# A change to a kernel

A Trainium2 kernel in raw Bass for eight cores. Each change is traced through the code before it is run; then its result is given, and at the end why.

## The inputs

From the reference program:

~~~python
kernel_name = 'mk_prb_d1_jaxref_1024_a71427'
def setup_inputs(seed: int = 0):
    np.random.seed(seed)
    _w = jnp.asarray
    def _L0_attn_setup():
        import jax, jax.numpy as jnp
        import numpy as np
        H = 1024
        NH = 16
        HD = H // NH
        key = jax.random.key(seed)
        ks = jax.random.split(key, 9)
        s = 0.02
        return {'hidden_states': jax.random.normal(ks[0], (2, 2048, H), dtype=jnp.float32), 'Wq': jax.random.normal(ks[1], (H, H), dtype=jnp.float32) * s, 'bq': jnp.zeros((H,), dtype=jnp.float32), 'Wk': jax.random.normal(ks[2], (H, H), dtype=jnp.float32) * s, 'bk': jnp.zeros((H,), dtype=jnp.float32), 'Wv': jax.random.normal(ks[3], (H, H), dtype=jnp.float32) * s, 'bv': jnp.zeros((H,), dtype=jnp.float32), 'Wo': jax.random.normal(ks[4], (H, H), dtype=jnp.float32) * s, 'bo': jnp.zeros((H,), dtype=jnp.float32)}
    _L0_attn_in = _L0_attn_setup()
    def _L0_ffn_setup():
        import jax, jax.numpy as jnp
        import numpy as np
        B, N, D = (4, 2048, 1024)
        SPARSITY = 0.01
        key = jax.random.key(seed)
        k1, k2, k3 = jax.random.split(key, 3)
        x = jax.random.normal(k1, (B, N, D), dtype=jnp.float32)
        spatial = jax.random.normal(k2, (D, D), dtype=jnp.float32) * 0.02
        freq = jnp.fft.fft(spatial, axis=-1)
        k = int(D * SPARSITY)
        mag = jnp.abs(freq)
        kth = jax.lax.top_k(mag, k)[0][:, -1:]
        w_sparse = jnp.where(mag >= kth, freq, 0.0 + 0j)
        bias = jax.random.normal(k3, (D,), dtype=jnp.float32) * 0.01
        return {'x': x, 'w_freq_real': jnp.real(w_sparse).astype(jnp.float32), 'w_freq_imag': jnp.imag(w_sparse).astype(jnp.float32), 'bias': bias}
    _L0_ffn_in = _L0_ffn_setup()
    _d = {
        "L0_attn_hidden_states": _L0_attn_in["hidden_states"],
        "L0_attn_Wq": _L0_attn_in["Wq"],
        "L0_attn_bq": _L0_attn_in["bq"],
        "L0_attn_Wk": _L0_attn_in["Wk"],
        "L0_attn_bk": _L0_attn_in["bk"],
        "L0_attn_Wv": _L0_attn_in["Wv"],
        "L0_attn_bv": _L0_attn_in["bv"],
        "L0_attn_Wo": _L0_attn_in["Wo"],
        "L0_attn_bo": _L0_attn_in["bo"],
        "L0_ffn_w_freq_real": _L0_ffn_in["w_freq_real"],
        "L0_ffn_w_freq_imag": _L0_ffn_in["w_freq_imag"],
        "L0_ffn_bias": _L0_ffn_in["bias"],
    }
    _x0 = _d["L0_attn_hidden_states"]
    _d["L0_attn_hidden_states"] = jax.random.normal(jax.random.fold_in(jax.random.key(seed), 1), (8, 4096, 1024), dtype=_x0.dtype)
    del _x0
    return _d
~~~

## The kernel

This version passes the check below. Parts that the changes do not touch are left out, as marked.

~~~python
import contextlib
import numpy as np
import concourse.bass as bass
import concourse.mybir as mybir
from concourse.bass_utils import run_bass_kernel_spmd
F32 = mybir.dt.float32
F16 = mybir.dt.float16
AF = mybir.ActivationFunctionType
ALU = mybir.AluOpType
T = 4096
D = 1024
NPAIR = 8
NG = 64
NST = 16
NSTEP = NG * NST
NTT = T // 128
NP = 5
LN64 = float(np.log(64.0))
SLOTS_A_STEP = 2.6
SLOTS_LAST = 3.0
CREDIT_MAX = 3.5
CHORE_A_STEP = 0.7
FIRST_F = 20
def pair_of(g):
    return g // 8
def d1_kinds(cp):
    return [("D1", cp + 2 * c, a) for a in range(8) for c in range(2)]
def d2_kinds(r):
    return [("D2", r, b, pp) for b in range(2) for pp in range(2)]
class Plan:
    def __init__(self):
        self.jobs = []
# ... lines 33 to 40 left out
        self.con_ord = {}
        self.where = {}
        self.bank = {}
        self.before = {}
        self.last_bank = 1
        self.holder = [None, None]
        self._build()
    @staticmethod
    def n_slots(kind):
        return {"V": 16, "F": 9, "D1": 4, "D2": 8}.get(kind[0], 8)
    @staticmethod
    def cost(kind):
        return 0.5 if kind[0] in ("V", "D2") else 1.0
    def _begin(self, kind):
        self.jobs.append(kind)
        j = len(self.jobs) - 1
        self.where[kind] = j
        self.bank[j] = 1 - self.last_bank
        if kind[0] != "Z":
            self.last_bank = self.bank[j]
        self.before[j] = self.holder[self.bank[j]]
        self.holder[self.bank[j]] = j
        return j
    def _end(self, j):
        if self.jobs[j][0] != "Z":
            self.fil_ord[j] = len(self.fil_ord)
        self.con_ord[j] = len(self.con_ord)
    def _build(self):
# ... lines 69 to 78 left out
        for cp in range(2):
# ... lines 80 to 84 left out
        back = dft + [("V", 1, b) for b in range(16)]
        back += [("F", r) for r in range(FIRST_F)]
        back += [("V", 2, b) for b in range(16)]
        back += [("F", r) for r in range(FIRST_F, 64)]
        back += [("V", 3, b) for b in range(16)]
        first = []
        ended_at, chore_at = {}, {}
        now, at, credit, time = None, 0, 0.0, 0.0
        def job_ready(kind, s):
            if kind[0] == "D1":
                cp = kind[1] % 2
                return chore_at.get(("U", cp, kind[2], 5 if cp else 3), s) < s
            if kind[0] == "D2":
                return chore_at.get(("W", kind[1], 9), s) < s
            return True
        def chore_ready(c, s):
            if c[0] == "U":
                if c[2] >= 2:
                    need = [("D1", c[1], c[2] - 2), ("D1", c[1] + 2, c[2] - 2)]
                else:
                    need = d1_kinds(0)[-4:] if c[1] else []
            else:
                need = d1_kinds(c[1] % 2)
                if c[1] >= 2:
                    need = need + d2_kinds(c[1] - 2)
                elif c[1] == 1:
                    need = need + d2_kinds(2)
            return all(ended_at.get(k, s) < s for k in need)
        for s in range(NSTEP):
            g, d = divmod(s, NST)
            p, qs = divmod(g, 8)
            if d == 0:
                if g + 2 < NG:
                    first.append(("Q", g + 2))
                if p < 7:
                    first.append(("K", p + 1, qs))
            if p == 7 and qs >= 1 and d == 4:
                back += [("O", 8 * (qs - 1) + i) for i in range(8)]
            if s >= NST - 1:
                credit = min(credit + (SLOTS_LAST if p == 7 else SLOTS_A_STEP), CREDIT_MAX)
                time = min(time + CHORE_A_STEP, 1.5)
            mine = []
            while todo and chore_ready(todo[0], s) and time > 0.0:
                c = todo.pop(0)
                time -= 0.7 if c[0] == "W" and c[2] < 6 else 0.42
                chore_at[c] = s
                self.chore_ord[c] = len(self.chore_ord)
                mine.append(c)
            self.chores.append(mine)
            here, ended = [], []
            while now is not None or first or back:
                if now is None:
                    pick = first or back
                    if not job_ready(pick[0], s):
                        break
                    now, at = self._begin(pick.pop(0)), 0
                kind = self.jobs[now]
                if credit < self.cost(kind):
                    break
                credit -= self.cost(kind)
                here.append((now, at))
                at += 1
                if at == self.n_slots(kind):
                    self._end(now)
                    ended.append(now)
                    ended_at[kind] = s
                    now = None
            self.slots.append(here)
            self.done.append(ended)
            if d == 0 and g >= 1:
                self.z_at[s] = self._begin(("Z", g - 1))
                self._end(self.z_at[s])
        assert not todo
        assert now is None or self.jobs[now][0] == "O"
        self.open_at_end = (now, at)
        self.z_last = self._begin(("Z", NG - 1))
        self._end(self.z_last)
        if now is not None:
            self._end(now)
            self.tail.append(now)
        for kind in back + [("O", 56 + i) for i in range(8)]:
            j = self._begin(kind)
            self._end(j)
            self.tail.append(j)
        self.ended_at = ended_at
        for g in range(2, NG):
            assert ended_at[("Q", g)] < NST * g - 2
        for p in range(1, 8):
            assert ended_at[("K", p, 7)] < 8 * NST * p - 2
        for v in range(1, 4):
            assert ended_at[("V", v, 15)] < 16 * NST * v - 2
def build_nc():
    plan = Plan()
    jobs = plan.jobs
    nc = bass.Bass("TRN2", target_bir_lowering=False)
    x_d = nc.dram_tensor("x", [T, D], F32, kind="ExternalInput").ap()
    wq_d = nc.dram_tensor("wq", [128, 8, 1024], F32, kind="ExternalInput").ap()
    wk_d = nc.dram_tensor("wk", [128, 8, 1024], F32, kind="ExternalInput").ap()
    wv_d = nc.dram_tensor("wv", [128, 4, 2048], F32, kind="ExternalInput").ap()
    wo_d = nc.dram_tensor("wo", [128, 8, 1024], F32, kind="ExternalInput").ap()
    bqk_d = nc.dram_tensor("bqkT", [128, 16], F32, kind="ExternalInput").ap()
    bo_d = nc.dram_tensor("bo_row", [1, D], F32, kind="ExternalInput").ap()
    fb_d = nc.dram_tensor("fb_row", [1, D], F32, kind="ExternalInput").ap()
    bv_d = nc.dram_tensor("bv_row", [4, 512], F32, kind="ExternalInput").ap()
    wr_d = nc.dram_tensor("wr", [128, 8, 1024], F32, kind="ExternalInput").ap()
    wi_d = nc.dram_tensor("wi", [128, 8, 1024], F32, kind="ExternalInput").ap()
    tw_d = nc.dram_tensor("twid", [128, 6144], F16, kind="ExternalInput").ap()
    ident_d = nc.dram_tensor("ident", [128, 128], F16, kind="ExternalInput").ap()
    eb_d = nc.dram_tensor("eb", [128, 128], F16, kind="ExternalInput").ap()
    one_d = nc.dram_tensor("ones", [128, 64], F16, kind="ExternalInput").ap()
    out_d = nc.dram_tensor("out", [T, D], F32, kind="ExternalOutput").ap()
    part_d = nc.dram_tensor("part_scr", [64, 128, 512], F32, kind="Internal").ap()
    def sb(name, cols, dt=F16):
        return nc.alloc_sbuf_tensor(name, [128, cols], dt).ap()
    XNT = sb("xnt", 8 * T)
    SL = sb("slots", 9 * 4096)
    KB = sb("kbuf", 2 * 4096)
    QB = sb("qbuf", 3 * 512)
    PB = sb("pbuf", NP * 2048)
    PSB = sb("psum_p", 2 * 2048)
    WKB = sb("wkb", 2 * 1024)
    WQB = sb("wqb", 2 * 1024)
    WVB = sb("wvb", 2048)
    XH = sb("xh", 3 * 512, F32)
    RT = sb("rt", 512, F32)
    R16 = sb("r16", 16, F32)
    BVB = sb("bvb", 512)
    BZ = sb("bz", 1024)
    EB = sb("ebt", 128)
    ID = sb("identt", 128)
    ONE = sb("onest", 64)
    BQK = sb("bqkt", 16, F32)
    ST = sb("st", 2 * 12, F32)
    MV = sb("mv", 8 * 2, F32)
    LNV = sb("lnv", 8, F32)
    RSTD = sb("rstd", 8, F32)
    EPSB = sb("epsb", 1, F32)
    def slot(i):
        return SL[:, i * 4096:(i + 1) * 4096]
    def ot(p):
        return slot(8 if p == 0 else p - 1)
    def pbuf(s):
        return PB[:, (s % NP) * 2048:(s % NP + 1) * 2048]
    def psb(g):
        return PSB[:, (g % 2) * 2048:(g % 2 + 1) * 2048]
    def qbuf(g):
        return QB[:, (g % 3) * 512:(g % 3 + 1) * 512]
    def kbuf(p):
        return KB[:, (p % 2) * 4096:(p % 2 + 1) * 4096]
    def xh(r):
        return XH[:, (r % 3) * 512:(r % 3 + 1) * 512]
    MM = SL[:, 6 * 4096:8 * 4096]
    GB = SL[:, 2 * 4096:4 * 4096]
    TMP = SL[:, 4 * 4096:4 * 4096 + 2048]
    TW = SL[:, 4 * 4096 + 2048:6 * 4096]
    WS = WVB.rearrange("p (m q c) -> p m q c", m=2, q=4)
    xh16 = XH.bitcast(F16)
    EO = [xh16[:, i * 512:(i + 1) * 512] for i in range(2)]
    UB = xh16[:, 1024:3072]
    x_a = SL[:, 2 * 4096:5 * 4096].bitcast(F32)
    XT = [x_a[:, i * 1024:(i + 1) * 1024] for i in range(6)]
    XN = [SL[:, 5 * 4096 + i * 1024:5 * 4096 + (i + 1) * 1024] for i in range(4)]
    def ub(c, a):
        return UB[:, ((a % 2) * 2 + c) * 512:((a % 2) * 2 + c + 1) * 512]
    def tw(r, cc):
        return TW[:, (2 * r + cc) * 768:(2 * r + cc + 1) * 768]
    def gq(c, q):
        return GB[:, c * 4096 + q * 1024:c * 4096 + (q + 1) * 1024]
    def vq(c, rho):
        return {0: gq(c, 0), 1: TMP[:, 0:1024], 2: gq(c, 1), 3: TMP[:, 1024:2048]}[rho]
    def part(ap, m):
        return ap.rearrange("p (c m k) -> p m c k", c=2, m=2)[:, m]
    ps = [nc.alloc_psum_tensor(f"pS{i}", [128, 1024], F32).ap() for i in range(2)]
    po = [nc.alloc_psum_tensor(f"pO{i}", [128, 512], F32).ap() for i in range(2)]
    pf = [nc.alloc_psum_tensor(f"pF{i}", [128, 512], F32).ap() for i in range(2)]
    ptr = po[1].bitcast(F16)
    with contextlib.ExitStack() as stack:
        def sem(name):
            return stack.enter_context(nc.semaphore(name))
        s_con = sem("consts_in")
        s_tw = sem("twiddles_in")
        s_x = [sem(f"x_in{i}") for i in range(6)]
        s_w = sem("wf_in")
        s_wk = [sem(f"wk_in{i}") for i in range(2)]
        s_wq = [sem(f"wq_in{i}") for i in range(2)]
        s_wv = sem("wv_in")
        s_wo = sem("wo_in")
        s_hl = [sem(f"half_in{i}") for i in range(3)]
        s_hs = [sem(f"half_out{i}") for i in range(3)]
        s_ms = sem("memsets")
        s_st = sem("stats")
        s_rs = sem("rstd")
        s_xn = sem("xn")
        s_tp = sem("transposed")
        s_xt = sem("xnt")
        s_dft = sem("dft_sums")
        s_id = sem("identity_in")
# ... lines 282 to 287 left out
        s_nrm = sem("norm")
        s_fil = sem("filler")
        s_con2 = sem("consumed")
        blk = stack.enter_context(nc.Block())
        def adds_at(s):
            g, d = divmod(s, NST)
            return g * (NST - 1) + max(d, 1)
        @blk.tensor
        def _(te):
            def transposes(t):
                te.wait_ge(s_xn, t + 1)
                if t >= 1:
                    te.wait_ge(s_xt, t)
                for j in range(8):
                    at = 512 * (j % 2) + j // 2
                    last = te.transpose(ptr[:, j * 128:(j + 1) * 128],
                                        XN[t % 4][:, at:at + 509:4], ID)
                last.then_inc(s_tp, 1)
            def filler(j, i):
                kind = jobs[j]
                b = pf[plan.bank[j]]
                if i == 0 and plan.before[j] is not None:
                    te.wait_ge(s_con2, plan.con_ord[plan.before[j]] + 1)
                end = i == plan.n_slots(kind) - 1
                if kind[0] == "K":
# ... lines 313 to 334 left out
                elif kind[0] == "F":
                    t, h = divmod(kind[1], 2)
                    if i == 0 and kind[1] == 0:
                        te.wait_ge(s_con2, plan.con_ord[plan.where[("D2", 3, 1, 1)]] + 1)
                    if i < 8:
                        mm = te.matmul(b, XNT[:, i * T + t * 128:i * T + (t + 1) * 128],
# ... lines 341 to 353 left out
                elif kind[0] == "D2":
# ... lines 355 to 360 left out
                    col = cc * 512 + m * 256 + nb * 128
                    mm = te.matmul(b[:, h * 256:(h + 1) * 256], v[:, col:col + 128],
                                   tw(2 * pp + h, cc)[:, m * 256:(m + 1) * 256],
                                   start=(i2 == 0), stop=(i2 == 3), skip_group_check=True)
                else:
                    t, h = divmod(kind[1], 2)
                    if i == 0:
                        te.wait_ge(s_wo, 16)
                        te.wait_ge(s_nrm, 3 * (57 + t // 4))
                    mm = te.matmul(b, ot(i)[:, t * 128:(t + 1) * 128],
                                   XNT[:, i * T + h * 512:i * T + (h + 1) * 512],
                                   start=(i == 0), stop=end)
                if end:
                    mm.then_inc(s_fil, 1)
            def scores(u):
                g, kc = divmod(u, 32)
                p = pair_of(g)
                if kc == 0:
                    te.wait_ge(s_con2, plan.con_ord[plan.where[("Q", g)]] + 1)
                    if g % 8 == 0 and g > 0:
                        te.wait_ge(s_con2, plan.con_ord[plan.where[("K", p, 7)]] + 1)
                if g == 0 and kc % 4 == 0:
                    te.wait_ge(s_con2, plan.con_ord[plan.where[("K", 0, kc // 4)]] + 1)
                if u >= 2:
                    te.wait_ge(s_ex, u - 1)
# ... lines 386 to 390 left out
            def values(u):
                g, kc = divmod(u, 32)
                p = pair_of(g)
                if kc == 0:
                    if g >= 2:
                        te.wait_ge(s_nrm, 3 * (g - 1))
                    if g % 16 == 0 and g > 0:
                        te.wait_ge(s_con2, plan.con_ord[plan.where[("V", p // 2, 15)]] + 1)
                    if g == 1:
                        te.wait_ge(s_xt, NTT)
                if g == 0 and kc % 2 == 0:
                    te.wait_ge(s_con2, plan.con_ord[plan.where[("V", 0, kc // 2)]] + 1)
                v, b = slot(p)[:, kc * 128:(kc + 1) * 128], po[g % 2]
                e = pbuf(u // 2)[:, (u % 2) * 1024:(u % 2 + 1) * 1024]
                te.matmul(b[0:64, :], v[:, 0:64], e[:, 0:512], start=(kc == 0), stop=(kc == 31),
                          skip_group_check=True)
                mm = te.matmul(b[64:128, :], v[:, 64:128], e[:, 512:1024], start=(kc == 0),
                               stop=(kc == 31), tile_position=(0, 64), skip_group_check=True)
                if u % 2 == 1:
                    mm.then_inc(s_pv, 1)
            def sums(j):
                g = jobs[j][1]
                b, e = pf[plan.bank[j]], psb(g)
                te.wait_ge(s_con2, plan.con_ord[plan.before[j]] + 1)
                te.wait_ge(s_add, adds_at(NST * g + NST - 1))
                te.matmul(b[0:64, :], ONE, e[:, 0:512], start=True, stop=False, skip_group_check=True)
                te.matmul(b[64:128, :], ONE, e[:, 512:1024], start=True, stop=False,
                          tile_position=(0, 64), skip_group_check=True)
                te.matmul(b[0:64, :], ONE, e[:, 1024:1536], start=False, stop=True,
                          skip_group_check=True)
                te.matmul(b[64:128, :], ONE, e[:, 1536:2048], start=False, stop=True,
                          tile_position=(0, 64), skip_group_check=True).then_inc(s_z, 1)
# ... lines 423 to 437 left out
            for t in range(4):
                transposes(t)
            te.wait_ge(s_con, 3 * 16)
            te.wait_ge(s_bz, 2 * 16)
            for b in range(8):
# ... lines 443 to 457 left out
            for s in range(15, NSTEP):
                step(s)
            now, at = plan.open_at_end
            sums(plan.z_last)
            for j in plan.tail:
                for i in range(at if j == now else 0, 8):
                    filler(j, i)
        @blk.scalar
        def _(sc):
            sc.dma_start(out=ID, in_=ident_d).then_inc(s_id, 16)
            sc.dma_start(out=EB, in_=eb_d).then_inc(s_con, 16)
            sc.dma_start(out=ONE, in_=one_d).then_inc(s_con, 16)
            sc.dma_start(out=BQK, in_=bqk_d).then_inc(s_con, 16)
            def rstd(t):
                c = t % 8
                sc.wait_ge(s_st, 3 * (t + 1))
                sc.activation(LNV[:, c:c + 1], MV[:, 2 * c + 1:2 * c + 2], AF.Ln,
                              bias=EPSB).then_inc(s_rs, 1)
                sc.wait_ge(s_rs, 2 * t + 1)
                if t >= 8:
                    sc.wait_ge(s_xn, t - 7)
                sc.activation(RSTD[:, c:c + 1], LNV[:, c:c + 1], AF.Exp,
                              scale=-0.5).then_inc(s_rs, 1)
            def exps(u):
                s = u // 2
                if u % 2 == 0 and s >= NP:
                    sc.wait_ge(s_pv, s - NP + 1)
                    sc.wait_ge(s_add, adds_at(s - NP))
                sc.wait_ge(s_sc, u + 1)
                sc.activation(pbuf(s)[:, (u % 2) * 1024:(u % 2 + 1) * 1024], ps[u % 2], AF.Exp,
                              bias=-LN64, scale=0.125).then_inc(s_ex, 1)
            sc.wait_ge(s_ms, 2)
            rstd(0)
            rstd(1)
            for t in range(NTT):
                if t + 2 < NTT:
                    rstd(t + 2)
                sc.wait_ge(s_tp, t + 1)
                sc.activation(XNT.rearrange("p (j t) -> p j t", j=8)[:, :, t * 128:(t + 1) * 128],
                              ptr.rearrange("p (j t) -> p j t", j=8),
                              AF.Copy).then_inc(s_xt, 1)
                if t % 4 == 3:
                    exps(t - 3)
                    exps(t - 2)
                elif t % 4 == 0 and t >= 4:
                    exps(t - 2)
                    exps(t - 1)
            for u in range(30, 2 * NSTEP):
                exps(u)
        @blk.vector
        def _(v):
            v.memset(BZ, 0.0).then_inc(s_ms, 1)
            v.memset(EPSB, 1e-5).then_inc(s_ms, 1)
            def stats(t):
                x, c = XT[t % 6], t % 8
                v.wait_ge(s_x[t % 6], (t // 6 + 1) * 16)
                o = ST[:, (t % 2) * 12:(t % 2 + 1) * 12]
                v.bn_stats(o[:, 0:6], x[:, 0:512]).then_inc(s_st, 1)
                v.bn_stats(o[:, 6:12], x[:, 512:1024]).then_inc(s_st, 1)
                v.wait_ge(s_st, 3 * t + 2)
                if t >= 8:
                    v.wait_ge(s_xn, t - 7)
                v.bn_aggr(MV[:, 2 * c:2 * c + 2], o).then_inc(s_st, 1)
            def consume(j):
                kind, b = jobs[j], pf[plan.bank[j]]
                v.wait_ge(s_fil, plan.fil_ord[j] + 1)
                if kind[0] == "K":
                    p, tb = kind[1:]
                    op = v.tensor_scalar(kbuf(p)[:, tb * 512:(tb + 1) * 512], b,
                                         BQK[:, 8 + p:9 + p], None, ALU.add)
                elif kind[0] == "Q":
                    p = kind[1] // 8
                    op = v.tensor_scalar(qbuf(kind[1]), b, BQK[:, p:p + 1], None, ALU.add)
                elif kind[0] == "V":
                    g2, tt = kind[1:]
                    dst = SL[:, 2 * g2 * 4096:(2 * g2 + 2) * 4096].rearrange(
                        "p (r k c) -> p k r c", r=2, k=32)[:, 2 * tt:2 * tt + 2]
                    op = v.tensor_tensor(dst, b.rearrange("p (k r c) -> p k r c", k=2, r=2),
                                         BVB.rearrange("p (k r c) -> p k r c", k=2, r=2), ALU.add)
                elif kind[0] == "D1":
                    r, a = kind[1:]
                    q, cc = divmod(a, 2)
                    op = v.tensor_copy(gq(r // 2, q)[:, cc * 512:(cc + 1) * 512], b)
                elif kind[0] == "D2":
                    r, nb, pp = kind[1:]
                    jm = 2 * r + nb
                    dst = MM[:, jm * 1024:(jm + 1) * 1024].rearrange(
                        "p (k r) -> p r k", r=4)[:, 2 * pp:2 * pp + 2]
                    op = v.tensor_scalar_mul(dst, b.rearrange("p (r k) -> p r k", r=2), 1.0 / D)
                else:
                    r = kind[1] + (64 if kind[0] == "O" else 0)
                    v.wait_ge(s_hl[r % 3], (r // 3 + 1) * 16)
                    op = v.tensor_tensor(xh(r), b, xh(r), ALU.add)
                op.then_inc(s_con2, 1)
            def chore(c):
                n = plan.chore_ord[c]
                if n >= 1:
                    v.wait_ge(s_dft, n)
                if c[0] == "U":
                    cp, a, i = c[1:]
                    if i == 0:
                        v.wait_ge(s_w, 32 * (8 * cp + a + 1))
                    if i < 2:
                        if i == 0 and (cp or a >= 2):
                            prev = ("D1", cp + 2, a - 2) if a >= 2 else ("D1", 2, 6 + a)
                            v.wait_ge(s_fil, plan.fil_ord[plan.where[prev]] + 1)
                        op = v.tensor_tensor(EO[i].rearrange("p (m c) -> p m c", m=2),
                                             WS[:, :, i], WS[:, :, i + 2],
                                             ALU.subtract if cp else ALU.add)
                    elif cp == 0:
                        op = v.tensor_tensor(ub(i - 2, a), EO[0], EO[1],
                                             ALU.subtract if i == 3 else ALU.add)
                    else:
                        k, m = divmod(i - 2, 2)
                        op = v.tensor_tensor(ub(k, a)[:, m * 256:(m + 1) * 256],
                                             EO[0][:, m * 256:(m + 1) * 256],
                                             EO[1][:, (1 - m) * 256:(2 - m) * 256],
                                             ALU.add if k == m else ALU.subtract)
                else:
                    r, i = c[1:]
                    k = r // 2
                    t0, t1 = TMP[:, 0:1024], TMP[:, 1024:2048]
                    if i == 0 and r:
                        prev = ("D2", {2: 0, 1: 2, 3: 1}[r], 1, 1)
                        v.wait_ge(s_fil, plan.fil_ord[plan.where[prev]] + 1)
                    if i == 0:
                        v.wait_ge(s_con2, plan.con_ord[plan.where[("D1", r % 2 + 2, 7)]] + 1)
                    if i < 4:
                        lo, hi = gq(k, i // 2), gq(k, i // 2 + 2)
                        op = v.tensor_tensor(hi if i % 2 else (t1 if i else t0), lo, hi,
                                             ALU.subtract if i % 2 else ALU.add)
                    elif i < 6:
                        op = v.tensor_tensor(gq(k, i - 4), t0, t1,
                                             ALU.subtract if i == 5 else ALU.add)
                    else:
                        w, m = divmod(i - 6, 2)
                        op = v.tensor_tensor(part((t1 if w else t0), m), part(gq(k, 2), m),
                                             part(gq(k, 3), 1 - m),
                                             ALU.add if w == m else ALU.subtract)
                op.then_inc(s_dft, 1)
            def norm(j):
                g = jobs[j][1]
                p, qs = divmod(g, 8)
                v.wait_ge(s_z, g + 1)
                v.transpose(RT, pf[plan.bank[j]]).then_inc(s_con2, 1)
                v.wait_ge(s_con2, plan.con_ord[j] + 1)
                v.reciprocal(R16, RT[:, 0:512:32]).then_inc(s_nrm, 1)
                v.wait_ge(s_nrm, 3 * g + 1)
                v.transpose(RT.rearrange("p (b c) -> p b c", c=32),
                            R16.unsqueeze(2).to_broadcast([128, 16, 32])).then_inc(s_nrm, 1)
                v.wait_ge(s_nrm, 3 * g + 2)
                v.wait_ge(s_pv, NST * (g + 1))
                v.tensor_tensor(ot(p)[:, qs * 512:(qs + 1) * 512], po[g % 2], RT,
                                ALU.mult).then_inc(s_nrm, 1)
            def add(s):
                g, d = divmod(s, NST)
                if d == 1:
                    v.wait_ge(s_ex, 2 * s + 2)
                    if g >= 2:
                        v.wait_ge(s_z, g - 1)
                    v.tensor_tensor(psb(g), pbuf(s - 1), pbuf(s), ALU.add).then_inc(s_add, 1)
                elif d > 1:
                    v.wait_ge(s_ex, 2 * s + 2)
                    v.wait_ge(s_add, adds_at(s) - 1)
                    v.tensor_tensor(psb(g), psb(g), pbuf(s), ALU.add).then_inc(s_add, 1)
            for t in range(4):
                stats(t)
            v.wait_ge(s_con, 3 * 16)
            for b in range(8):
                if b < 7:
                    stats(4 * b + 4)
                    stats(4 * b + 5)
                if b == 0:
                    v.wait_ge(s_wv, 48)
                for j in plan.head[b]:
                    consume(j)
                if b < 7:
                    stats(4 * b + 6)
                if b:
                    add(2 * b - 1)
                if b < 7:
                    stats(4 * b + 7)
                add(2 * b)
            for s in range(15, NSTEP):
                add(s)
                for j in plan.done[s]:
                    if jobs[j][0] == "V" and jobs[j][2] == 0:
                        v.wait_ge(s_wv, (jobs[j][1] + 1) * 48)
                    consume(j)
                for c in plan.chores[s]:
# ... lines 648 to 654 left out
        def _(sp):
            for t in range(NTT):
                if t >= 6:
                    sp.wait_ge(s_xn, t - 5)
                sp.dma_start(out=XT[t % 6], in_=x_d[t * 128:(t + 1) * 128, :]).then_inc(s_x[t % 6], 16)
            sp.wait_ge(s_tp, NTT)
            sp.dma_start(out=TW, in_=tw_d).then_inc(s_tw, 16)
            def rows(d, r):
                return d[(r // 2) * 128:(r // 2 + 1) * 128, (r % 2) * 512:(r % 2 + 1) * 512]
            def load(r):
                src = rows(x_d, r) if r < 64 else part_d[r - 64]
                if r >= 3:
                    sp.wait_ge(s_hs[r % 3], (r // 3) * 16)
                sp.dma_start(out=xh(r), in_=src).then_inc(s_hl[r % 3], 16)
            sp.wait_ge(s_fil, plan.fil_ord[plan.where[("D1", 3, 7)]] + 1)
            load(0)
            load(1)
            for r in range(128):
                if r + 2 < 128:
                    load(r + 2)
                dst = part_d[r] if r < 64 else rows(out_d, r - 64)
                kind = ("F", r) if r < 64 else ("O", r - 64)
                sp.wait_ge(s_con2, plan.con_ord[plan.where[kind]] + 1)
                sp.dma_start(out=dst, in_=xh(r)).then_inc(s_hs[r % 3], 16)
            for b in range(3):
                sp.wait_ge(s_hs[b], len(range(b, 128, 3)) * 16)
        @blk.gpsimd
        def _(gp):
            def fil(kind):
                return plan.fil_ord[plan.where[kind]] + 1
            def load_wf(n):
                if n == 0:
                    gp.wait_ge(s_fil, fil(("V", 0, 15)))
                else:
                    cp, a = divmod(n - 1, 8)
                    gp.wait_ge(s_dft, plan.chore_ord[("U", cp, a, 1)] + 1)
                gp.dma_start(out=WVB[:, 0:1024], in_=wr_d[:, n % 8, :]).then_inc(s_w, 16)
                gp.dma_start(out=WVB[:, 1024:2048], in_=wi_d[:, n % 8, :]).then_inc(s_w, 16)
            def normed(t):
                c = t % 8
                gp.wait_ge(s_rs, 2 * t + 2)
                if t >= 4:
                    gp.wait_ge(s_tp, t - 3)
                gp.tensor_scalar(XN[t % 4], XT[t % 6], MV[:, 2 * c:2 * c + 1], RSTD[:, c:c + 1],
                                 ALU.subtract, ALU.mult).then_inc(s_xn, 1)
            def load_wk(p):
                if p >= 2:
                    gp.wait_ge(s_fil, fil(("K", p - 2, 7)))
                gp.dma_start(out=WKB[:, (p % 2) * 1024:(p % 2 + 1) * 1024],
                             in_=wk_d[:, p, :]).then_inc(s_wk[p % 2], 16)
            def load_wq(p):
                if p >= 2:
                    gp.wait_ge(s_fil, fil(("Q", 8 * (p - 2) + 7)))
                gp.dma_start(out=WQB[:, (p % 2) * 1024:(p % 2 + 1) * 1024],
                             in_=wq_d[:, p, :]).then_inc(s_wq[p % 2], 16)
            def load_wv(j):
                if j >= 1:
                    gp.wait_ge(s_fil, fil(("V", j - 1, 15)))
                    gp.wait_ge(s_con2, plan.con_ord[plan.where[("V", j - 1, 15)]] + 1)
                if j == 1:
                    gp.wait_ge(s_dft, plan.chore_ord[("U", 1, 7, 1)] + 1)
                gp.dma_start(out=WVB, in_=wv_d[:, j, :]).then_inc(s_wv, 16)
                for i in range(2):
                    gp.dma_start(out=BVB[:, i * 256:(i + 1) * 256],
                                 in_=bv_d[j:j + 1, i * 256:(i + 1) * 256].partition_broadcast(128)
                                 ).then_inc(s_wv, 16)
            load_wk(0)
            load_wq(0)
            load_wv(0)
            gp.wait_ge(s_ms, 1)
            gp.dma_start(out=BZ[0:1, :], in_=bo_d).then_inc(s_bz, 16)
            gp.dma_start(out=BZ[1:2, :], in_=fb_d).then_inc(s_bz, 16)
            load_wk(1)
            load_wq(1)
            for t in range(NTT):
                normed(t)
            load_wk(2)
            for n in range(16):
                load_wf(n)
# ... lines 734 to 738 left out
                    load_wq(p + 1)
                if p in (1, 3):
                    load_wv((p + 3) // 2)
            gp.wait_ge(s_fil, max(fil(("Q", 57)), fil(("V", 3, 15)), fil(("K", 7, 7)), fil(("F", 63))))
            gp.dma_start(out=XNT.rearrange("p (j t) -> p j t", j=8)[:, :, 0:1024],
                         in_=wo_d).then_inc(s_wo, 16)
    return nc
# ... lines 746 to 766 left out
    def by_column(w, n):
        return np.ascontiguousarray(
            np.asarray(w, f).T[feature].reshape(8, 128, n, D // n).transpose(1, 2, 0, 3).reshape(128, n, 8 * D // n))
# ... lines 770 to 797 left out
~~~

## The check

Each version is built for the chip and then run in the instruction-level simulator with its race detector on. The run must end, and the outputs must be finite and agree with the reference within bounds. A version can fail by a data race, a semaphore race, a deadlock, NaN or inf, wrong values, a read of memory that it has not written, or a refusal by the build. The simulator fills memory that was never written with NaN and refuses most reads of bytes that still belong to an earlier tile. The race detector takes semaphore waits and drains, with what follows from them, as order. Queue order serves between TensorE's matmuls and transposes, except in the row-tile case below; on another engine it does not order a compute instruction's write after an earlier compute instruction's read, whatever the distance. It also counts as data races, when nothing orders them, two engines on one PSUM bank and 32-partition quadrant, reads included; two matmuls from different row tiles of one tiling mode into one bank and quadrant; and two Pool instructions in which different Q7 cores both read or both write the same 16 partitions, the cores being counted from each operand's start partition. A wait on an engine's compute instruction covers its earlier compute instructions. Most reads of SBUF or PSUM bytes last written under another tensor's name are refused, padding included.

## Change 1, to the kernel above

~~~diff
--- before.py
+++ after.py
@@ -16,11 +16,13 @@
 NTT = T // 128
 NP = 5
 LN64 = float(np.log(64.0))
-SLOTS_A_STEP = 2.6
-SLOTS_LAST = 3.0
+SLOTS_A_STEP = 2.65
 CREDIT_MAX = 3.5
-CHORE_A_STEP = 0.7
+CHORE_A_STEP = 0.6
+NXH = 7
+AHEAD = 5
 FIRST_F = 20
+EARLY_Q = (56, 57, 58, 59)
 def pair_of(g):
     return g // 8
 def d1_kinds(cp):
@@ -47,7 +49,7 @@
         self._build()
     @staticmethod
     def n_slots(kind):
-        return {"V": 16, "F": 9, "D1": 4, "D2": 8}.get(kind[0], 8)
+        return {"V": 16, "F": 9, "D1": 4, "D2": 8, "O1": 6, "O2": 2}.get(kind[0], 8)
     @staticmethod
     def cost(kind):
         return 0.5 if kind[0] in ("V", "D2") else 1.0
@@ -93,9 +95,11 @@
         def job_ready(kind, s):
             if kind[0] == "D1":
                 cp = kind[1] % 2
-                return chore_at.get(("U", cp, kind[2], 5 if cp else 3), s) < s
+                return chore_at.get(("U", cp, kind[2], 5 if cp else 3), s) < s - 2
             if kind[0] == "D2":
-                return chore_at.get(("W", kind[1], 9), s) < s
+                return chore_at.get(("W", kind[1], 9), s) < s - 3
+            if kind[0] == "Q" and kind[1] in EARLY_Q:
+                return ended_at.get(("V", 3, 15), s) < s
             return True
         def chore_ready(c, s):
             if c[0] == "U":
@@ -114,14 +118,17 @@
             g, d = divmod(s, NST)
             p, qs = divmod(g, 8)
             if d == 0:
-                if g + 2 < NG:
+                if g == 48:
+                    first += [("K", 7, 0), ("K", 7, 1)] + [("Q", i) for i in EARLY_Q]
+                    back += [("O1", i) for i in range(64)]
+                if g + 2 < NG and g + 2 not in EARLY_Q:
                     first.append(("Q", g + 2))
-                if p < 7:
+                if p < 6 or (p == 6 and qs >= 2):
                     first.append(("K", p + 1, qs))
             if p == 7 and qs >= 1 and d == 4:
-                back += [("O", 8 * (qs - 1) + i) for i in range(8)]
+                back = [("O2", 8 * (qs - 1) + i) for i in range(8)] + back
             if s >= NST - 1:
-                credit = min(credit + (SLOTS_LAST if p == 7 else SLOTS_A_STEP), CREDIT_MAX)
+                credit = min(credit + SLOTS_A_STEP, CREDIT_MAX)
                 time = min(time + CHORE_A_STEP, 1.5)
             mine = []
             while todo and chore_ready(todo[0], s) and time > 0.0:
@@ -134,8 +141,8 @@
             here, ended = [], []
             while now is not None or first or back:
                 if now is None:
-                    pick = first or back
-                    if not job_ready(pick[0], s):
+                    pick = next((q for q in (first, back) if q and job_ready(q[0], s)), None)
+                    if pick is None:
                         break
                     now, at = self._begin(pick.pop(0)), 0
                 kind = self.jobs[now]
@@ -155,28 +162,35 @@
                 self.z_at[s] = self._begin(("Z", g - 1))
                 self._end(self.z_at[s])
         assert not todo
-        assert now is None or self.jobs[now][0] == "O"
+        assert now is None or self.jobs[now][0][0] == "O"
         self.open_at_end = (now, at)
         self.z_last = self._begin(("Z", NG - 1))
         self._end(self.z_last)
         if now is not None:
             self._end(now)
             self.tail.append(now)
-        for kind in back + [("O", 56 + i) for i in range(8)]:
+        for kind in back + [("O2", 56 + i) for i in range(8)]:
             j = self._begin(kind)
             self._end(j)
             self.tail.append(j)
         self.ended_at = ended_at
+        self.rows = [k for k in self.jobs if k[0] in ("F", "O1", "O2")]
+        self.row_of = {k: n for n, k in enumerate(self.rows)}
+        assert len(self.rows) == 192
+        for r in range(64):
+            assert self.row_of[("F", r)] + NXH <= self.row_of[("O1", r)]
+            assert self.row_of[("O1", r)] + NXH <= self.row_of[("O2", r)]
         for g in range(2, NG):
             assert ended_at[("Q", g)] < NST * g - 2
         for p in range(1, 8):
             assert ended_at[("K", p, 7)] < 8 * NST * p - 2
         for v in range(1, 4):
-            assert ended_at[("V", v, 15)] < 16 * NST * v - 2
+            for i in range(16):
+                assert ended_at[("V", v, i)] < 16 * NST * v + i - 2
 def build_nc():
     plan = Plan()
     jobs = plan.jobs
-    nc = bass.Bass("TRN2", target_bir_lowering=False)
+    nc = bass.Bass("TRN2", target_bir_lowering=False, dynamic_dma_scratch_size=8192)
     x_d = nc.dram_tensor("x", [T, D], F32, kind="ExternalInput").ap()
     wq_d = nc.dram_tensor("wq", [128, 8, 1024], F32, kind="ExternalInput").ap()
     wk_d = nc.dram_tensor("wk", [128, 8, 1024], F32, kind="ExternalInput").ap()
@@ -205,7 +219,7 @@
     WKB = sb("wkb", 2 * 1024)
     WQB = sb("wqb", 2 * 1024)
     WVB = sb("wvb", 2048)
-    XH = sb("xh", 3 * 512, F32)
+    XH = sb("xh", NXH * 512, F32)
     RT = sb("rt", 512, F32)
     R16 = sb("r16", 16, F32)
     BVB = sb("bvb", 512)
@@ -228,16 +242,18 @@
     def psb(g):
         return PSB[:, (g % 2) * 2048:(g % 2 + 1) * 2048]
     def qbuf(g):
+        if g in EARLY_Q:
+            return WVB[:, (g - EARLY_Q[0]) * 512:(g - EARLY_Q[0] + 1) * 512]
         return QB[:, (g % 3) * 512:(g % 3 + 1) * 512]
     def kbuf(p):
         return KB[:, (p % 2) * 4096:(p % 2 + 1) * 4096]
-    def xh(r):
-        return XH[:, (r % 3) * 512:(r % 3 + 1) * 512]
+    def xh(n):
+        return XH[:, (n % NXH) * 512:(n % NXH + 1) * 512]
     MM = SL[:, 6 * 4096:8 * 4096]
     GB = SL[:, 2 * 4096:4 * 4096]
     TMP = SL[:, 4 * 4096:4 * 4096 + 2048]
     TW = SL[:, 4 * 4096 + 2048:6 * 4096]
-    WS = WVB.rearrange("p (m q c) -> p m q c", m=2, q=4)
+    WB = [WVB, TMP]
     xh16 = XH.bitcast(F16)
     EO = [xh16[:, i * 512:(i + 1) * 512] for i in range(2)]
     UB = xh16[:, 1024:3072]
@@ -264,13 +280,13 @@
         s_con = sem("consts_in")
         s_tw = sem("twiddles_in")
         s_x = [sem(f"x_in{i}") for i in range(6)]
-        s_w = sem("wf_in")
+        s_w = [sem(f"wf_in{i}") for i in range(2)]
         s_wk = [sem(f"wk_in{i}") for i in range(2)]
         s_wq = [sem(f"wq_in{i}") for i in range(2)]
         s_wv = sem("wv_in")
         s_wo = sem("wo_in")
-        s_hl = [sem(f"half_in{i}") for i in range(3)]
-        s_hs = [sem(f"half_out{i}") for i in range(3)]
+        s_hl = [sem(f"half_in{i}") for i in range(NXH)]
+        s_hs = [sem(f"half_out{i}") for i in range(NXH)]
         s_ms = sem("memsets")
         s_st = sem("stats")
         s_rs = sem("rstd")
@@ -364,11 +380,13 @@
                                    start=(i2 == 0), stop=(i2 == 3), skip_group_check=True)
                 else:
                     t, h = divmod(kind[1], 2)
+                    first, count = (0, 6) if kind[0] == "O1" else (6, 2)
                     if i == 0:
                         te.wait_ge(s_wo, 16)
-                        te.wait_ge(s_nrm, 3 * (57 + t // 4))
-                    mm = te.matmul(b, ot(i)[:, t * 128:(t + 1) * 128],
-                                   XNT[:, i * T + h * 512:i * T + (h + 1) * 512],
+                        te.wait_ge(s_nrm, 3 * 48 if kind[0] == "O1" else 3 * (57 + t // 4))
+                    c = first + i
+                    mm = te.matmul(b, ot(c)[:, t * 128:(t + 1) * 128],
+                                   XNT[:, c * T + h * 512:c * T + (h + 1) * 512],
                                    start=(i == 0), stop=end)
                 if end:
                     mm.then_inc(s_fil, 1)
@@ -394,12 +412,10 @@
                 if kc == 0:
                     if g >= 2:
                         te.wait_ge(s_nrm, 3 * (g - 1))
-                    if g % 16 == 0 and g > 0:
-                        te.wait_ge(s_con2, plan.con_ord[plan.where[("V", p // 2, 15)]] + 1)
                     if g == 1:
                         te.wait_ge(s_xt, NTT)
-                if g == 0 and kc % 2 == 0:
-                    te.wait_ge(s_con2, plan.con_ord[plan.where[("V", 0, kc // 2)]] + 1)
+                if g % 16 == 0 and kc % 2 == 0:
+                    te.wait_ge(s_con2, plan.con_ord[plan.where[("V", p // 2, kc // 2)]] + 1)
                 v, b = slot(p)[:, kc * 128:(kc + 1) * 128], po[g % 2]
                 e = pbuf(u // 2)[:, (u % 2) * 1024:(u % 2 + 1) * 1024]
                 te.matmul(b[0:64, :], v[:, 0:64], e[:, 0:512], start=(kc == 0), stop=(kc == 31),
@@ -460,7 +476,7 @@
             now, at = plan.open_at_end
             sums(plan.z_last)
             for j in plan.tail:
-                for i in range(at if j == now else 0, 8):
+                for i in range(at if j == now else 0, plan.n_slots(jobs[j])):
                     filler(j, i)
         @blk.scalar
         def _(sc):
@@ -545,9 +561,9 @@
                         "p (k r) -> p r k", r=4)[:, 2 * pp:2 * pp + 2]
                     op = v.tensor_scalar_mul(dst, b.rearrange("p (r k) -> p r k", r=2), 1.0 / D)
                 else:
-                    r = kind[1] + (64 if kind[0] == "O" else 0)
-                    v.wait_ge(s_hl[r % 3], (r // 3 + 1) * 16)
-                    op = v.tensor_tensor(xh(r), b, xh(r), ALU.add)
+                    n = plan.row_of[kind]
+                    v.wait_ge(s_hl[n % NXH], (n // NXH + 1) * 16)
+                    op = v.tensor_tensor(xh(n), b, xh(n), ALU.add)
                 op.then_inc(s_con2, 1)
             def chore(c):
                 n = plan.chore_ord[c]
@@ -555,14 +571,16 @@
                     v.wait_ge(s_dft, n)
                 if c[0] == "U":
                     cp, a, i = c[1:]
+                    n = 8 * cp + a
+                    ws = WB[n % 2].rearrange("p (m q c) -> p m q c", m=2, q=4)
                     if i == 0:
-                        v.wait_ge(s_w, 32 * (8 * cp + a + 1))
+                        v.wait_ge(s_w[n % 2], 32 * (n // 2 + 1))
                     if i < 2:
                         if i == 0 and (cp or a >= 2):
                             prev = ("D1", cp + 2, a - 2) if a >= 2 else ("D1", 2, 6 + a)
                             v.wait_ge(s_fil, plan.fil_ord[plan.where[prev]] + 1)
                         op = v.tensor_tensor(EO[i].rearrange("p (m c) -> p m c", m=2),
-                                             WS[:, :, i], WS[:, :, i + 2],
+                                             ws[:, :, i], ws[:, :, i + 2],
                                              ALU.subtract if cp else ALU.add)
                     elif cp == 0:
                         op = v.tensor_tensor(ub(i - 2, a), EO[0], EO[1],
@@ -620,24 +638,35 @@
                     v.wait_ge(s_ex, 2 * s + 2)
                     v.wait_ge(s_add, adds_at(s) - 1)
                     v.tensor_tensor(psb(g), psb(g), pbuf(s), ALU.add).then_inc(s_add, 1)
-            for t in range(4):
-                stats(t)
-            v.wait_ge(s_con, 3 * 16)
-            for b in range(8):
-                if b < 7:
-                    stats(4 * b + 4)
-                    stats(4 * b + 5)
+            def normed(t):
+                c = t % 8
+                v.wait_ge(s_rs, 2 * t + 2)
+                if t >= 4:
+                    v.wait_ge(s_tp, t - 3)
+                v.tensor_scalar(XN[t % 4], XT[t % 6], MV[:, 2 * c:2 * c + 1], RSTD[:, c:c + 1],
+                                ALU.subtract, ALU.mult).then_inc(s_xn, 1)
+            def first_jobs(b):
                 if b == 0:
+                    v.wait_ge(s_con, 3 * 16)
                     v.wait_ge(s_wv, 48)
                 for j in plan.head[b]:
                     consume(j)
-                if b < 7:
-                    stats(4 * b + 6)
-                if b:
-                    add(2 * b - 1)
-                if b < 7:
-                    stats(4 * b + 7)
-                add(2 * b)
+            stats(0)
+            stats(1)
+            for t in range(NTT):
+                b, k = divmod(t, 4)
+                if t + 2 < NTT:
+                    stats(t + 2)
+                normed(t)
+                if b and k == 1:
+                    first_jobs(b - 1)
+                if b and k == 3:
+                    add(2 * b - 2)
+                if b >= 2 and k == 0:
+                    add(2 * b - 3)
+            first_jobs(7)
+            add(13)
+            add(14)
             for s in range(15, NSTEP):
                 add(s)
                 for j in plan.done[s]:
@@ -659,44 +688,43 @@
                 sp.dma_start(out=XT[t % 6], in_=x_d[t * 128:(t + 1) * 128, :]).then_inc(s_x[t % 6], 16)
             sp.wait_ge(s_tp, NTT)
             sp.dma_start(out=TW, in_=tw_d).then_inc(s_tw, 16)
-            def rows(d, r):
+            def tile(d, r):
                 return d[(r // 2) * 128:(r // 2 + 1) * 128, (r % 2) * 512:(r % 2 + 1) * 512]
-            def load(r):
-                src = rows(x_d, r) if r < 64 else part_d[r - 64]
-                if r >= 3:
-                    sp.wait_ge(s_hs[r % 3], (r // 3) * 16)
-                sp.dma_start(out=xh(r), in_=src).then_inc(s_hl[r % 3], 16)
+            def load(n):
+                kind, r = plan.rows[n]
+                if n >= NXH:
+                    sp.wait_ge(s_hs[n % NXH], (n // NXH) * 16)
+                sp.dma_start(out=xh(n), in_=tile(x_d, r) if kind == "F" else part_d[r]
+                             ).then_inc(s_hl[n % NXH], 16)
             sp.wait_ge(s_fil, plan.fil_ord[plan.where[("D1", 3, 7)]] + 1)
-            load(0)
-            load(1)
-            for r in range(128):
-                if r + 2 < 128:
-                    load(r + 2)
-                dst = part_d[r] if r < 64 else rows(out_d, r - 64)
-                kind = ("F", r) if r < 64 else ("O", r - 64)
-                sp.wait_ge(s_con2, plan.con_ord[plan.where[kind]] + 1)
-                sp.dma_start(out=dst, in_=xh(r)).then_inc(s_hs[r % 3], 16)
-            for b in range(3):
-                sp.wait_ge(s_hs[b], len(range(b, 128, 3)) * 16)
+            for n in range(AHEAD):
+                load(n)
+            for n in range(192):
+                if n + AHEAD < 192:
+                    load(n + AHEAD)
+                kind, r = plan.rows[n]
+                sp.wait_ge(s_con2, plan.con_ord[plan.where[(kind, r)]] + 1)
+                sp.dma_start(out=tile(out_d, r) if kind == "O2" else part_d[r], in_=xh(n)
+                             ).then_inc(s_hs[n % NXH], 16)
+            for b in range(NXH):
+                sp.wait_ge(s_hs[b], len(range(b, 192, NXH)) * 16)
         @blk.gpsimd
         def _(gp):
             def fil(kind):
                 return plan.fil_ord[plan.where[kind]] + 1
             def load_wf(n):
+                w = WB[n % 2]
                 if n == 0:
                     gp.wait_ge(s_fil, fil(("V", 0, 15)))
-                else:
-                    cp, a = divmod(n - 1, 8)
+                elif n == 1:
+                    gp.wait_ge(s_tp, NTT)
+                elif n == 9:
+                    gp.wait_ge(s_fil, fil(("D2", 2, 1, 1)))
+                if n >= 2:
+                    cp, a = divmod(n - 2, 8)
                     gp.wait_ge(s_dft, plan.chore_ord[("U", cp, a, 1)] + 1)
-                gp.dma_start(out=WVB[:, 0:1024], in_=wr_d[:, n % 8, :]).then_inc(s_w, 16)
-                gp.dma_start(out=WVB[:, 1024:2048], in_=wi_d[:, n % 8, :]).then_inc(s_w, 16)
-            def normed(t):
-                c = t % 8
-                gp.wait_ge(s_rs, 2 * t + 2)
-                if t >= 4:
-                    gp.wait_ge(s_tp, t - 3)
-                gp.tensor_scalar(XN[t % 4], XT[t % 6], MV[:, 2 * c:2 * c + 1], RSTD[:, c:c + 1],
-                                 ALU.subtract, ALU.mult).then_inc(s_xn, 1)
+                gp.dma_start(out=w[:, 0:1024], in_=wr_d[:, n % 8, :]).then_inc(s_w[n % 2], 16)
+                gp.dma_start(out=w[:, 1024:2048], in_=wi_d[:, n % 8, :]).then_inc(s_w[n % 2], 16)
             def load_wk(p):
                 if p >= 2:
                     gp.wait_ge(s_fil, fil(("K", p - 2, 7)))
@@ -726,8 +754,6 @@
             gp.dma_start(out=BZ[1:2, :], in_=fb_d).then_inc(s_bz, 16)
             load_wk(1)
             load_wq(1)
-            for t in range(NTT):
-                normed(t)
             load_wk(2)
             for n in range(16):
                 load_wf(n)
@@ -739,7 +765,7 @@
                     load_wq(p + 1)
                 if p in (1, 3):
                     load_wv((p + 3) // 2)
-            gp.wait_ge(s_fil, max(fil(("Q", 57)), fil(("V", 3, 15)), fil(("K", 7, 7)), fil(("F", 63))))
+            gp.wait_ge(s_fil, max(fil(("Q", 57)), fil(("V", 3, 15)), fil(("K", 7, 1)), fil(("F", 63))))
             gp.dma_start(out=XNT.rearrange("p (j t) -> p j t", j=8)[:, :, 0:1024],
                          in_=wo_d).then_inc(s_wo, 16)
     return nc
~~~

### Trace

1. The diff, hunk by hunk.
- Constants: `SLOTS_A_STEP` 2.65, `CHORE_A_STEP` 0.6, new `NXH`, `AHEAD`, `EARLY_Q`.
- `n_slots`: O splits into O1 (6 slots) and O2 (2).
- `job_ready`: D1 lags its chore by 3 steps, D2 by 4; early Q jobs wait for V(3,15).
- Planner loop: new lists at g 48, O2 put in front of `back`, a ready test over both lists.
- Asserts: row distances, per-tile V deadlines.
- DMA scratch 8192; `XH` grows from 3 to 7 tiles; `qbuf` of 56..59 lies in `WVB`; `WB = [WVB, TMP]`.
- Semaphores: `s_w` becomes two, `s_hl`/`s_hs` seven each.
- Tensor engine: O1/O2 filler, per-tile V waits, tail length.
- Vector: row index by `row_of`, chores read `WB[n % 2]`, `normed` moves here from Pool.
- SP: 192 rows. Pool: `load_wf` double-buffered, `normed` removed, `wo` wait moved to K(7,1).

2. SBUF space, in bytes per partition. XNT 65536, SL 73728, KB 16384, QB 3072, PB 20480 and PSB 8192 sum to 187392. WKB, WQB and WVB add 12288, giving 199680. XH is 7*512*4 = 14336, giving 214016. RT 2048, R16 64, BVB 1024 and BZ 2048 give 219200. EB, ID and ONE add 640; BQK 64, ST 96, MV 64, LNV 32, RSTD 32 and EPSB 4 bring 220132. The Trainium skill's SBUF page gives 224 KiB active (229376) less descriptor scratch; with 8192 reserved, about 221,000 remain. It fits by about 900 bytes, the same margin as before (211940 of about 212,800).

3. `normed` on Vector. Does it read `RSTD` and `MV` before they are final? `v.wait_ge(s_rs, 2 * t + 2)` follows both activations of tile t, which follow `s_st >= 3(t+1)`. `XN[t % 4]` is reused after `s_tp >= t-3`, so transpose t-4 has ended. At t=0 nothing older exists; at t=31 it asks for 28. Ordered.

4. Could the head now deadlock? Vector runs `normed(5)` before `first_jobs(0)`. `normed(5)` needs `rstd(5)`, which Scalar issues at its t=3 before `exps(0)`. `normed(5)` also needs `s_tp >= 2`, met by the first four transposes. `add(1)` comes at t=8 and needs exps 2 and 3, issued at Scalar's t=4. The Tensor engine's interleaving there is left out, so this closes only on the Vector and Scalar sides.

5. `XH` against EO and UB. These alias the first 3072 fp16 values, 6144 bytes, which are tiles 0..2. `load(0)` to `load(4)` wait for `s_fil` of D1(3,7), the last reader of UB. Tiles 3..6 have no alias. Row reuse waits `s_hs[n % NXH] >= (n // NXH) * 16`: n=7 asks 16, n=191 asks 27*16 on slot 2. Each slot has at most one store in flight, because its next load waits for that store. Clean.

6. `TMP` as a weight buffer. `TMP` covers the bytes of `XT[4]`. `load_wf(1)` waits `s_tp >= 32`, after every `normed` read. For n=9 the earlier users include the W chores of r = 0 and 2 and the D2 matmuls that read `vq(c, 1)` and `vq(c, 3)`. `elif n == 9: gp.wait_ge(s_fil, fil(("D2", 2, 1, 1)))` covers them. No race here, but the wait is a new dependency on filler progress.

7. Who waits on that load? Chore U(1,1,0) has n = 9 and runs `v.wait_ge(s_w[1], 32 * (4 + 1))`, that is 160. Loads 1, 3, 5 and 7 give 128, so load 9 is required. The chain is: Vector at U(1,1,0) waits for load 9, and load 9 waits for the Tensor engine to finish D2(2,1,1). The question is whether Vector must do something later in its own program before that job can finish.

8. Planned place of U(1,1,0). The lines that fill `todo` are left out, but the printed ones fix the order needed. The `prev` table `{2: 0, 1: 2, 3: 1}` gives W order 0, 2, 1, 3. D1 of r=1 and r=3 rewrites `gq(r // 2, q)`, so W0 and W2 must precede U(1,2), whose `need` includes D1(1,0). W1 needs `d1_kinds(1)`. So after W2 only U(1,…) chores can come, unless U(1,1,0) stands even earlier. `chore_ready` for U(1, a<2) asks only for `d1_kinds(0)[-4:]`, long ended, and nothing about D2(2).

9. Step count. Let W(2,9) be planned at step S. The time left after it is above -0.42, and each step adds 0.6. U(1,1,0) is the seventh chore after it (U(1,0,0..5) come between), so it is popped once the added time exceeds 6*0.42 = 2.52 less the remainder. By S+5 the sum is above -0.42 + 3.0 = 2.58, so it is planned at S+5 at the latest.

10. Planned place of D2(2). The new `job_ready` asks `chore_at[W(2,9)] < s - 3`, so the first job begins no earlier than S+4. Each job costs 8*0.5 = 4. Credit is capped at 3.5, so at S+4 at most 3.5 is spent and at S+5 at most 6.15 in all. The first job ends at S+5, the second at S+6 at the earliest (8.8 against 8), and the fourth needs 16, about S+9. Q or K jobs in between only delay it.

11. Vector's order per step is `add(s)`, then `consume` of `plan.done[s]`, then `plan.chores[s]`. At U(1,1,0), in step S+5 or before, at most the first D2(2) job has been consumed. The second job's `consume`, and every later one, stands behind U(1,1,0).

12. Can the Tensor engine still finish D2(2,1,1) alone? `filler` at i == 0 waits `s_con2` for `plan.before[j]`, the previous holder of the bank. Two filler banks alternate. With D2(2) in `d2_kinds` order, job three takes the bank of job one, and job four takes the bank of job two. Job four, (2,1,1), therefore needs the second job consumed, or a still later Z or other job that holds the bank. All of these are Vector instructions after U(1,1,0). The `con_ord` count cannot be reached by anything else.

13. Does something else break the cycle? `s_con2` is incremented only by Vector; Pool is in order and sits at the wait of load 9. The plan does not model this DMA wait, so its asserts do not notice. Before the change one buffer, `WVB`, was used, and no load waited for D2. The cycle is Vector (U(1,1,0)) → Pool (load 9) → Tensor (D2(2,1,1)) → Vector (consume of the second D2 job).

14. Remaining places. Early Q in `WVB`: Q 56..59 begin after V(3,15) has ended, its last weight reader. O1 reads `ot(0..5)`, pairs finished by group 47, under `s_nrm >= 144`. `wo` lands in columns 0..1023; the late K(7,2..7) tiles read tokens from 1024 up, so K(7,1) suffices. No fault found in these.

15. Weighing. The plan's asserts cannot be evaluated fully by hand, so a build failure is possible. The cycle in step 13 depends on the hidden `todo` and D2 order only as far as the printed dependencies already force them, and it does not depend on timing. The forecast is that the run stops with Vector waiting on `wf_in1` at U(1,1,0).

Verdict before the run: it deadlocks (chance of passing: 8 in 100).

### Result

The version deadlocked.

~~~text
DeadlockException: Deadlock detected!
simulate(): machine quiescent with 5 timeline(s) still parked — deadlock:
  Core 0: PE waits for DVE, DVE waits for PL, PL waits for PE.
  Core 0: PE is stuck at I-2063 (EventSemaphore, just before kernel.py:340): consumed (Sem146) is 64 and must be >= 65. DVE I-22590 (TensorScalarPtr, kernel.py:562) would add 1, but comes 7 instructions after I-22583, where DVE is stuck; 431 more instructions would add to it.
  Core 0: DVE is stuck at I-22583 (EventSemaphore, just before kernel.py:582): wf_in1 (Sem109) is 128 and must be >= 160. PL I-27686 (DMACopy, kernel.py:726) would add 16, but comes 2 instructions after I-27684, where PL is stuck; 7 more instructions would add to it.
  Core 0: PL is stuck at I-27684 (EventSemaphore, just before kernel.py:726): filler (Sem145) is 61 and must be >= 64. PE I-2109 (Matmult, kernel.py:340) would add 1, but comes 46 instructions after I-2063, where PE is stuck; 370 more instructions would add to it.
  Core 0: SP is stuck at I-26874 (EventSemaphore, just before kernel.py:697): filler (Sem145) is 61 and must be >= 84. PE I-2109 (Matmult, kernel.py:340) would add 1, but comes 46 instructions after I-2063, where PE is stuck; 370 more instructions would add to it.
  Core 0: ACT is stuck at I-16183 (EventSemaphore, just before kernel.py:503): scores (Sem139) is 195 and must be >= 196. PE I-2069 (Matmult, kernel.py:407) would add 1, but comes 6 instructions after I-2063, where PE is stuck; 1852 more instructions would add to it.
~~~

## Trying a fix

Steps 7 to 13 found this cycle: DVE needs wf_in1 at 160 from 128, PL needs filler at 64 from 61, PE needs consumed at 65 from 64. `WB[1]` must avoid `TMP`; unaliased `XH` tiles 3 and 4 are idle until D1(3,7), with the plan unchanged.

~~~diff
--- before.py
+++ after.py
@@ -254,6 +254,6 @@
     TMP = SL[:, 4 * 4096:4 * 4096 + 2048]
     TW = SL[:, 4 * 4096 + 2048:6 * 4096]
-    WB = [WVB, TMP]
     xh16 = XH.bitcast(F16)
+    WB = [WVB, xh16[:, 3072:5120]]
     EO = [xh16[:, i * 512:(i + 1) * 512] for i in range(2)]
     UB = xh16[:, 1024:3072]
@@ -717,8 +717,4 @@
                 if n == 0:
                     gp.wait_ge(s_fil, fil(("V", 0, 15)))
-                elif n == 1:
-                    gp.wait_ge(s_tp, NTT)
-                elif n == 9:
-                    gp.wait_ge(s_fil, fil(("D2", 2, 1, 1)))
                 if n >= 2:
                     cp, a = divmod(n - 2, 8)
~~~

Load 9 then waits only for U(0,7,1), which precedes U(1,1,0) on Vector, so the cycle opens. The 2048 values end at 5120, exactly tile 4, beyond `UB`, and no space is added. Row loads wait for D1(3,7), hence for U(1,7,1). Planning is untouched, so its asserts still hold. The remaining risk is a fault in later code, such as O1 and O2 or the early Q jobs, that the stop hid. Chance of passing: 84 in 100.

The patched version passed the check.

The run confirms that the cycle is gone and no second fault lay behind it in the check; a chip was not tried. The patch cures the fault: both waits that guarded `TMP` go, and double buffering stays. It gives up only `TMP` as the buffer; tiles 5 and 6 of `XH` would serve too. That D1(3,7) follows U(1,7,1) rests on left-out D1 waits. Dropping the `s_tp` wait was not tested alone.

## Why change 1 failed

The deciding rule is in the code: each engine meets its waits in program order, so a wait must not need an instruction that stands behind it on the engine it holds. Before the change each frequency weight went into `WVB`, and a load waited only for V(0,15) or for a U chore. A chip would hang too: the Trainium skill's page on debugging hangs lists unsatisfiable semaphore waits as a usual cause.

The trace in hindsight. The forecast was right, and steps 7 to 13 decided it. Recounted: 220132 bytes of about 221,000; U(1,1,0) by S+5 (2.58 against 2.52); D2(2,1,1) no earlier than S+9 (3.5 + 5*2.65 = 16.75 against 16).

Step 12 allowed for another holder of the bank. The Tensor engine was parked two filler jobs earlier than that step's final D2(2,1,1): `filler` was 61, so the job with order 61 was waiting, and D2(2,1,1) has order 63. That job's matmul is on line 340, outside the D2 branch, so it is likely a Q or K job; its lines are left out. It waited for the consume of a D2 job, so the cycle is the same.

Step 8 inferred the order of `todo` from printed dependencies, and the deadlock agrees with it. Step 4 left the Tensor side of the head open; the passing run of the patched version closes it. That run also went through the early Q jobs and the O1 and O2 rows, in which step 14 found no fault.

To carry over. When a static plan orders one engine's work and a change adds a DMA wait on another engine's progress, check that the DMA's consumer stands after every instruction of its own engine that this progress needs, or give the DMA a buffer that needs no such wait.
